# A change to a kernel

A Trainium2 kernel in raw Bass. Each change is traced through the code before it is run; then its result is given, and at the end why.

## The kernel

This version passes the check below. Parts that the changes do not touch are left out, as marked.

~~~python
from contextlib import ExitStack
import concourse.bass as bass
from concourse import mybir
F32 = mybir.dt.float32
BF16 = mybir.dt.bfloat16
I32 = mybir.dt.int32
U32 = mybir.dt.uint32
ALU = mybir.AluOpType
ACT = mybir.ActivationFunctionType
AX_X = mybir.AxisListType.X
P = 128
ALPHA = 0.2
NEG_INF = -9e15
EPS = 1e-5
FAR = 1 << 20
def graph_attention_and_routed_experts(nc, x, adj, W, a_1, a_2, a_12, W_1, W_2, gate_w, gate_b, w1, b1, w2, b2,
                                       gamma, beta, out):
    G, N, D = x.shape
    TPG = N // P
    TILES = G * TPG
    TOK = G * N
    E, _, F = w1.shape
    FC = F // P
    K = 2
    assert D == P and N == 512 and FC == 2 and E == 16
    META = 2
    ROW = D + META
    BIN = TOK + P
    PAD_ROW = E * BIN
# ... lines 30 to 45 stand in the diff
    results = nc.dram_tensor("expert_results", (TOK * K, D), F32, kind="Internal").ap()
    with ExitStack() as ctx:
        def sb(name, shape, dt=F32):
            return ctx.enter_context(nc.sbuf_tensor(name, shape, dt))
        def sem(name):
            return ctx.enter_context(nc.semaphore(name))
        bank = [ctx.enter_context(nc.psum_tensor(f"bank{i}", [P, 512], F32)) for i in range(8)]
        ident = sb("ident", [P, P])
# ... lines 54 to 57 left out
        bin_start = sb("bin_start", [P, E])
        tile_no = sb("tile_no", [P, XC])
# ... lines 60 to 79 left out
        b2_all = sb("b2_all", [P, E * D])
        gamma_all = sb("gamma_all", [P, D])
        beta_all = sb("beta_all", [P, D])
        x_sb = sb("x_sb", [P, TILES, D])
        token2 = sb("token2", [P, K, TILES], U32)
        row_min = sb("row_min", [P, TPG])
        row_sum = sb("row_sum", [P, TILES])
        gap = sb("gap", [P, TPG])
        gate_exp = sb("gate_exp", [P, TPG])
        gate_sum = sb("gate_sum", [P, TPG])
        with ExitStack() as graph_only:
            adj_sb = graph_only.enter_context(nc.sbuf_tensor("adj_sb", [P, TPG, N], I32))
            no_edge = graph_only.enter_context(nc.sbuf_tensor("no_edge", [P, TPG, N], BF16))
# ... lines 93 to 99 stand in the diff
        vh = sb("vh", [P, 2, TPG, 2 * D])
        probT = sb("probT", [P, 2, N])
        z = sb("z", [P, TPG, D])
        z_exp = sb("z_exp", [P, TPG, D])
        rinv = sb("rinv", [P, TPG])
        bn = sb("bn", [P, 2 * TPG, 6])
# ... lines 106 to 109 left out
        row_out = sb("row_out", [P, RB, K, TPG, ROW])
        slots = sb("slots", [P, RB, TPG, K], U32)
        x2T = sb("x2T", [P, N])
        logit = sb("logit", [P, TPG, E])
        top = sb("top", [P, TPG, 8])
# ... lines 115 to 135 stand in the diff
        hidT = sb("hidT", [P, NB, F])
        y = sb("y", [P, XS, D])
# ... lines 138 to 144 stand in the diff
        s_b1, s_b1_cols = sem("b1_transposed"), sem("b1_cols_copied")
        s_wt, s_wt_sb = sem("setup_matmul_done"), sem("setup_copied")
        s_x, s_adj = [sem(f"x_loaded_{u}") for u in range(3)], sem("adj_loaded")
        s_mask = sem("mask_made")
# ... lines 149 to 166 left out
        s_tab, s_tab_done, s_pad = sem("table_steps"), sem("table_made"), sem("padding_written")
        s_diag, s_spread = sem("table_diagonals_made"), sem("table_spread")
        s_padrow = sem("pad_tile_written")
        s_xg = [sem(f"tokens_loaded_{u}") for u in range(XS)]
        s_tx, s_xgt = sem("xgT_done"), sem("xgT_copied")
        s_mm1, s_hr = sem("hidden_done"), sem("hidden_relu_made")
        s_w1 = [sem(f"expert_w1_loaded_{u}") for u in range(WS)]
        s_mm2, s_y = sem("expert_out_done"), sem("expert_out_made")
        s_sc = [sem(f"results_scattered_{u}") for u in range(XS)]
        s_gap, s_gexp, s_biased = sem("gap_made"), sem("gate_exp_made"), sem("bias_added")
# ... lines 177 to 184 stand in the diff
            if not isinstance(value, int) or value > 0:
                eng.wait_ge(s, value)
        def settle(eng):
            eng.sem_inc(s_settled[eng.engine.name], 1)
        def tiles_of(array, k):
            return array[:, k * TPG:(k + 1) * TPG] if isinstance(k, int) else array[:, bass.ds(k * TPG, TPG)]
        def xg_of(k):
# ... lines 192 to 198 stand in the diff
        class Steps:
            def __init__(self, eng, s, turn, each, done=0):
                self.eng, self.s, self.turn, self.each, self.n = eng, s, turn, each, done
            def did(self, ins):
                ins.then_inc(self.s, 1)
                self.n += 1
            def wait(self):
                self.eng.wait_ge(self.s, self.turn * self.each + self.n)
            def end(self):
                assert self.n == self.each, (self.n, self.each)
        def turns(body, after=3):
# ... lines 210 to 221 left out
        class TileNumbers:
# ... lines 223 to 225 left out
            def fetch(self, k):
                if k >= TURNS or k in self.held:
                    return
                old = self.held.pop(k - 2, None)
                if old is not None:
                    for r in old[1]:
                        self.eng.free_register(r)
                self.held[k] = int_registers(self.eng, self.table, k * TU, TU, self.high)
            def of(self, t):
                self.fetch(t // TU)
                return self.held[t // TU][0][t % TU]
# ... lines 237 to 249 stand in the diff
        LATE = 5
        GATE_STEPS, SLOT_STEPS = 3, 3
# ... lines 252 to 257 stand in the diff
            x_v = x.rearrange("g (i p) d -> g p i d", p=P)
            adj_v = adj.rearrange("g (i p) j -> g p i j", p=P)
            def bcast(v, n):
                return v.rearrange("(a n) -> a n", a=1).to_broadcast((P, n))
            def load_x(g):
                sp.dma_start(xg_of(g), x_v[g]).then_inc(s_x[g % 3], 16)
            def load_adj(g):
                wait_for(sp, s_mask, g)
                sp.dma_start(adj_sb[:, :, :], adj_v[g]).then_inc(s_adj, 16)
            load_x(0)
            sp.dma_start(a2_sb[:, :], a_2).then_inc(s_first_w, 16)
            sp.dma_start(a1_sb[:, :], a_1).then_inc(s_first_w, 16)
            load_adj(0)
            load_x(1)
            sp.dma_start(gate_sb[:, :], gate_w).then_inc(s_gate_w, 16)
            sp.dma_start(gate_bias[:, :], bcast(gate_b, E)).then_inc(s_gate_w, 16)
            load_x(2)
            for g in range(1, G):
# ... lines 276 to 278 left out
                if g == 2:
                    sp.dma_start(b1_rows[:, :], b1.rearrange("e (c p) -> (e c) p", p=P)).then_inc(s_late, 16)
                    sp.dma_start(gamma_all[:, :], bcast(gamma, D)).then_inc(s_late, 16)
                    sp.dma_start(beta_all[:, :], bcast(beta, D)).then_inc(s_late, 16)
                if g == 3:
                    sp.dma_start(w2_sb[:, :].rearrange("p (a d) -> p a d", d=D),
                                 w2.rearrange("e (c p) d -> p (e c) d", p=P)).then_inc(s_late, 16)
                if g == 4:
                    sp.dma_start(b2_all[:, :], bcast(b2.rearrange("e d -> (e d)"), E * D)).then_inc(s_late, 16)
            sp.wait_ge(s_const, 1)
            sp.dma_start(bins[PAD_ROW:PAD_ROW + P, :], pad_rows[:, :]).then_inc(s_padrow, 16)
            sp.wait_ge(s_padrow, 16)
            sp.wait_ge(s_tab, 1)
            at, regs = int_registers(sp, base_i, 0, E // 2, PAD_ROW)
            for e in range(E // 2):
                sp.dma_start(bins[bass.ds(at[e], P), :], pad_rows[:, :]).then_inc(s_pad, 16)
            free_registers(sp, regs)
            sp.wait_ge(s_tab_done, 1)
# ... lines 297 to 334 stand in the diff
            nc.gpsimd.memset(ident[:, :], 0.0)
            nc.gpsimd.memset(before_bf[:, :], 1.0)
            nc.gpsimd.memset(ones_bf[:, :], 1.0)
            nc.gpsimd.memset(ones[:, :], 1.0)
# ... lines 339 to 341 left out
            nc.gpsimd.memset(pad_rows[:, D:D + 1].bitcast(U32), FAR)
            nc.gpsimd.affine_select(ident[:, :], ident[:, :], [[-1, P]], ALU.not_equal, 1.0, base=0,
                                    channel_multiplier=1)
            nc.gpsimd.affine_select(before_bf[:, :], before_bf[:, :], [[1, P]], ALU.is_gt, 0.0, base=0,
                                    channel_multiplier=-1).then_inc(s_early, 1)
            pool.wait_ge(s_early, 2)
            nc.gpsimd.tensor_copy(ident_bf[:, :], ident[:, :])
            nc.gpsimd.iota(expert_no[:, :], [[1, E]], base=0, channel_multiplier=0,
# ... lines 350 to 360 stand in the diff
                nc.gpsimd.tensor_scalar(var_eps[:, o:o + TPG], mv[:, o:o + TPG, 1:2].rearrange("p a b -> p (a b)"), EPS,
                                        None, ALU.add).then_inc(s_pow[o // TPG], 1)
                pool.wait_ge(s_pow[o // TPG], n)
                if o == 0:
                    wait_for(pool, s_feat, n - 1)
                nc.gpsimd.tensor_tensor(rstd[:, o:o + TPG], var_eps[:, o:o + TPG], half[:, o:o + TPG],
                                        ALU.pow).then_inc(done, 1)
# ... lines 368 to 398 left out
                    after_masked(k, 3)
                    scatter_row(k - 4, 3, 0)
                    after_prob(k, 3)
                    scatter_row(k - 4, 3, 1)
# ... lines 403 to 429 stand in the diff
            act.dma_start(a12_sb[:, :], a_12).then_inc(s_first_w, 16)
            act.preload_act_table(ACT.Exp)
            act.dma_start(W21[:, 0:D], W_2).then_inc(s_gnn_w, 16)
            act.dma_start(W21[:, D:2 * D], W_1).then_inc(s_gnn_w, 16)
# ... lines 434 to 447 left out
            def relu(k, i):
                act.wait_ge(s_s, k * TPG + i + 1)
                nc.scalar.activation(relu4[:, i % 2, :], bank[i % 2][:, :], ACT.Relu, scale=4.0).then_inc(s_relu, 1)
# ... lines 451 to 467 left out
            def features_copy(g, b):
                act.wait_ge(s_ft, g + 1)
                nc.scalar.activation(featT[:, b, :], bank[4][:, :], ACT.Identity, bias=ones[:, 0:1]).then_inc(s_ft_sb, 1)
            def queries_copy(g, b):
# ... lines 472 to 474 left out
                nc.scalar.activation(qT[:, b, :], bank[5][:, :], ACT.Identity, bias=u1[:, :]).then_inc(s_qt_sb, 1)
# ... lines 476 to 478 left out
            def features(g):
                act.wait_ge(s_fshift, g + 1)
                wait_for(act, s_ft, g)
                for c in range(TPG):
                    last = nc.scalar.activation(feat[:, c, :], x_sb[:, g * TPG + c, :], ACT.Identity,
                                                bias=feat_shift[:, c:c + 1], scale=rstd[:, c:c + 1])
                last.then_inc(s_feat, 1)
# ... lines 486 to 528 left out
            at, regs = int_registers(act, base_i, E // 2, E // 2, PAD_ROW)
            for e in range(E // 2):
                act.dma_start(bins[bass.ds(at[e], P), :], pad_rows[:, :]).then_inc(s_pad, 16)
            free_registers(act, regs)
            act.wait_ge(s_tab_done, 1)
# ... lines 534 to 539 stand in the diff
                nc.scalar.copy(xgT[:, t % NB, :], xT_of(t)).then_inc(s_xgt, 1)
            def hidden_relu(t):
                e = experts.of(t)
                act.wait_ge(s_mm1, t + 1)
                wait_for(act, s_mm2, t - NB + 1)
                for c in range(FC):
# ... lines 546 to 566 stand in the diff
            pe.wait_ge(s_const, 1)
            pe.wait_ge(s_first_w, 16 * 4)
            nc.tensor.transpose(bank[0][:, 0:P], W_sb[:, :], ident[:, :])
            nc.tensor.transpose(bank[0][:, P:2 * P], a12_sb[:, :], ident[:, :]).then_inc(s_wt, 1)
            pe.wait_ge(s_wt_sb, 2)
            mm(bank[1][:, 0:D], a12T[:, :], WT[:, :], start=True, stop=True)
            mm(bank[1][:, D:D + 1], WT[:, :], a1_sb[:, :], start=True, stop=True)
            mm(bank[1][:, D + 1:D + 2], WT[:, :], a2_sb[:, :], start=True, stop=True).then_inc(s_wt, 1)
            pe.wait_ge(s_wt_sb, 3)
            mm(bank[2][:, 0:D], WT[:, :], C_sb[:, :], start=True, stop=True).then_inc(s_wt, 1)
# ... lines 577 to 579 left out
            mm(bank[1][:, 2 * D:2 * D + 1], ones[:, :], u1[:, :], start=True, stop=True).then_inc(s_wt, 1)
            pe.wait_ge(s_M, 3)
            mm(bank[0][:, 0:1], M_sb[:, :], ones[:, 0:1], start=True, stop=True).then_inc(s_wt, 1)
            def prob_transposes(g, i):
                pe.wait_ge(s_exp, g * TPG + i + 1)
                wait_for(pe, s_pto if i % 2 else s_pte, g * 2 + i // 2)
                for c in range(TPG):
                    last = nc.tensor.transpose(bank[2 + i % 2][:, c * P:(c + 1) * P], prob[:, i, c * P:(c + 1) * P],
                                               ident[:, :])
                last.then_inc(s_pt, 1)
            def scores(k, b, i):
# ... lines 591 to 595 left out
                mm(bank[i % 2][:, :], qT[:, b, i * P:(i + 1) * P], featT[:, b, :], start=False, stop=True).then_inc(s_s, 1)
            def values(g, b, i):
# ... lines 598 to 601 left out
                for c in range(TPG):
                    last = mm(bank[6][:, i * P:(i + 1) * P], probT[:, i % 2, c * P:(c + 1) * P], vh[:, b, c, 0:D],
                              start=(c == 0), stop=(c == TPG - 1))
                last.then_inc(s_pv, 1)
            def ranks(g):
                pe.wait_ge(s_member, g + 1)
                for a in range(TPG + 1):
                    o = bank[7][:, E * (a + 1):E * (a + 2)]
                    for c in range(a):
                        last = mm(o, ones_bf[:, :], member[:, c, :], start=(c == 0), stop=(a == TPG and c == a - 1))
                    if a < TPG:
                        last = mm(o, before_bf[:, :], member[:, a, :], start=(a == 0), stop=True)
                last.then_inc(s_rank, 1)
            def features_products(k, b):
# ... lines 616 to 619 left out
                for i in range(TPG):
                    last = mm(bank[4 + i // 2][:, (i % 2) * 2 * D:(i % 2 + 1) * 2 * D],
                              featT[:, b, i * P:(i + 1) * P], W21[:, :], start=True, stop=True)
                    if i % 2:
                        last.then_inc(s_hv, 1)
            def rows_transposes(g):
                pe.wait_ge(s_x2n, g + 1)
                wait_for(pe, s_slot, g)
                for c in range(TPG):
                    last = nc.tensor.transpose(bank[7][:, c * P:(c + 1) * P], row_out[:, g % RB, 0, c, 0:D], ident[:, :])
                last.then_inc(s_x2t, 1)
            def logits(g):
# ... lines 632 to 634 left out
                for c in range(TPG):
                    last = mm(bank[7][:, E * (c + 1):E * (c + 2)], x2T[:, c * P:(c + 1) * P], gate_sb[:, :],
                              start=True, stop=True)
                last.then_inc(s_logit, 1)
            def features_transposes(g):
                pe.wait_ge(s_feat, g + 1)
                wait_for(pe, s_hv_sb, 2 * g - 1)
                for i in range(TPG):
                    last = nc.tensor.transpose(bank[4][:, i * P:(i + 1) * P], feat[:, i, :], ident[:, :])
                last.then_inc(s_ft, 1)
            def queries(g, b):
                pe.wait_ge(s_ft_sb, g + 1)
                wait_for(pe, s_hv_sb, 2 * g)
                mm(bank[5][:, :], M_sb[:, :], featT[:, b, :], start=True, stop=True).then_inc(s_qt, 1)
# ... lines 649 to 683 left out
            pe.wait_ge(s_late, 16 * LATE)
            nc.tensor.transpose(bank[1][:, 0:E * FC], b1_rows[:, :], ident[0:E * FC, 0:E * FC]).then_inc(s_b1, 1)
            pe.wait_ge(s_diag, 1)
            for j in range(2):
                last = mm(bank[0][:, j * XT:(j + 1) * XT], ones[0:XP, :], diag[0:XP, j, :], start=True, stop=True)
            last.then_inc(s_spread, 1)
            pe.wait_ge(s_tab_done, 1)
            pe.wait_ge(s_b1_cols, 1)
# ... lines 692 to 698 stand in the diff
                pe.wait_ge(s_w1[t % WS], 16 * (t // WS + 1))
                for c in range(FC):
                    m1 = mm(hidden_of(t, c), w1_cur[:, t % WS, c * P:(c + 1) * P], xgT[:, t % NB, :], start=True, stop=True)
                m1.then_inc(s_mm1, 1)
            def second(t):
                e = experts.of(t)
                pe.wait_ge(s_hr, t + 1)
                for c in range(FC):
# ... lines 707 to 728 stand in the diff
            def xt(k, i):
                t = k * TPG + i
                return x_sb[:, t, :] if isinstance(t, int) else x_sb[:, bass.ds(t, 1), :].rearrange("p a d -> p (a d)")
            def mask(k):
                dve.wait_ge(s_adj, 16 * (k + 1))
                wait_for(dve, s_s, k * TPG)
                V.tensor_scalar(no_edge[:, :, :], adj_sb[:, :, :], 0.0, NEG_INF, ALU.is_le, ALU.mult).then_inc(s_mask, 1)
            def stats(k, o, s_stats, s_made):
                settle(dve)
                for i in range(TPG):
                    last = V.bn_stats(bn[:, o + i, :], xt(k, i))
                last.then_inc(s_stats, 1)
                dve.wait_ge(s_stats, k + 1)
                settle(dve)
                for i in range(TPG):
                    last = V.bn_aggr(mv[:, o + i, :], bn[:, o + i, :])
                last.then_inc(s_made, 1)
            V.memset(mv[:, :, :], 1.0).then_inc(s_bn, 1)
            dve.wait_ge(s_bn, 1)
            def scores(k, i):
# ... lines 749 to 751 left out
                V.tensor_tensor_reduce(prob[:, i, :], bank[i % 2][:, :], relu4[:, i % 2, :], -ALPHA, 3e38,
                                       ALU.add, ALU.min, row_min[:, i:i + 1]).then_inc(s_em, 1)
# ... lines 754 to 758 left out
            def elu_parts(g, b):
# ... lines 760 to 762 left out
                zs.wait()
                for i in range(TPG):
                    last = V.scalar_tensor_tensor(out=z[:, i, :], in0=bank[6][:, i * P:(i + 1) * P],
                                                  scalar=rinv[:, i:i + 1], in1=vh[:, b, i, D:2 * D], op0=ALU.mult,
                                                  op1=ALU.add)
                last.then_inc(s_z, 1)
            def elu_sum(g):
# ... lines 770 to 774 left out
                zs.wait()
                zs.did(V.scalar_tensor_tensor(out=xg_of(g), in0=z_exp[:, :, :], scalar=1.0, in1=xg_of(g),
                                              op0=ALU.min, op1=ALU.add))
                zs.wait()
                zs.end()
            def feature_shift(g):
                dve.wait_ge(s_rs1, g + 1)
                wait_for(dve, s_feat, g)
                V.scalar_tensor_tensor(out=feat_shift[:, :], in0=mv[:, 0:TPG, 0:1].rearrange("p a b -> p (a b)"), scalar=-1.0,
                                       in1=rstd[:, 0:TPG], op0=ALU.mult, op1=ALU.mult).then_inc(s_fshift, 1)
            def rows(g):
                dve.wait_ge(s_rs2, g + 1)
                bin_wait(dve, g - RB)
                for i in range(TPG):
                    last = V.tensor_scalar(row_out[:, g % RB, 0, i, 0:D], xt(g, i), mv[:, TPG + i, 0:1],
                                           rstd[:, TPG + i:TPG + i + 1], ALU.subtract, ALU.mult)
                last.then_inc(s_x2n, 1)
            def query_weights():
                dve.wait_ge(s_wt_sb, 5)
                dve.wait_ge(s_wt, 3)
                V.tensor_reduce(M_rows[:, 0:1], bank[2][:, 0:D], AX_X, ALU.add).then_inc(s_M, 1)
                dve.wait_ge(s_M, 1)
                V.tensor_scalar(M_rows[:, 1:2], M_rows[:, 0:1], u2[:, 0:1], -1.0 / D, ALU.subtract, ALU.mult).then_inc(s_M, 1)
                dve.wait_ge(s_M, 2)
                V.tensor_scalar(M_sb[:, :], bank[2][:, 0:D], M_rows[:, 1:2], None, ALU.add).then_inc(s_M, 1)
            def query_bias():
                dve.wait_ge(s_wt, 4)
                V.scalar_tensor_tensor(out=u1[:, :], in0=bank[1][:, 2 * D:2 * D + 1], scalar=-1.0 / D, in1=u1[:, :],
                                       op0=ALU.mult, op1=ALU.add).then_inc(s_u1, 1)
# ... lines 804 to 807 left out
                V.tensor_tensor(u1[:, :], u1[:, :], bank[0][:, 0:1], ALU.subtract).then_inc(s_u1, 1)
# ... lines 809 to 850 left out
            def gate(g):
# ... lines 852 to 857 left out
                s.wait()
                settle(dve)
                for i in range(TPG):
                    last = V.max(top[:, i, :], logit[:, i, :])
                s.did(last)
                s.wait()
# ... lines 864 to 867 left out
                V.tensor_tensor(gap[:, :], top[:, :, 1:2].rearrange("p a b -> p (a b)"),
                                top[:, :, 0:1].rearrange("p a b -> p (a b)"), ALU.subtract).then_inc(s_gap, 1)
                dve.wait_ge(s_gap, g + 1)
                s.did(V.tensor_tensor(onehot[:, :, :].rearrange("p (a k) e -> p a k e", k=K),
                                      expert_no[:, :].rearrange("p (a k e) -> p a k e", a=1, k=1).to_broadcast((P, TPG, K, E)),
                                      top_no[:, :, 0:K].rearrange("p a (k e) -> p a k e", e=1).to_broadcast((P, TPG, K, E)),
                                      ALU.is_equal))
                s.wait()
                oh = onehot[:, :, :].rearrange("p (a k) e -> p a k e", k=K)
                V.tensor_tensor(member[:, :, :], oh[:, :, 0, :], oh[:, :, 1, :], ALU.add).then_inc(s_member, 1)
                s.end()
            def slot(g):
# ... lines 880 to 886 stand in the diff
                              token2[:, :, g * TPG:(g + 1) * TPG])
                s.wait()
# ... lines 889 to 895 stand in the diff
                V.tensor_tensor(row_out[:, r, 1, :, D + 1:D + 2].rearrange("p a b -> p (a b)"), gate_exp[:, :],
                                row_out[:, r, 0, :, D + 1:D + 2].rearrange("p a b -> p (a b)"), ALU.mult)
                with nc.allow_low_precision(reason="summed in float32; row numbers are whole"):
                    V.tensor_reduce(slots[:, r, :, :].rearrange("p a k -> p (a k)"), picked[:, :, :], AX_X,
# ... lines 900 to 939 stand in the diff
                for c in range(XC):
                    last = V.tensor_scalar(diag[0:XP, j, c * XP:(c + 1) * XP], ident[0:XP, 0:XP], col[0:XP, 2 + j, c:c + 1],
# ... lines 942 to 1000 stand in the diff
    import numpy as _np
    import concourse.bacc as _bacc
    from concourse import mybir as _mybir
    from concourse.bass_utils import run_bass_kernel_spmd as _run
# ... lines 1005 to 1014 left out
~~~

## The check

Each version is built for the chip and then run in the instruction-level simulator with its race detector on. The run must end, and the outputs must be finite and agree with the reference within bounds. A version can fail by a data race, a semaphore race, a deadlock, NaN or inf, wrong values, a read of memory that it has not written, or a refusal by the build. The simulator fills memory that was never written with NaN and refuses most reads of bytes that still belong to an earlier tile.

## Change 1, to the kernel above

~~~diff
--- before.py
+++ after.py
@@ -30,16 +30,16 @@
     TU = 16
     XS = 16
     WS = 12
-    NB = 8
+    NB = 6
+    WF = 8
     XT = TOK * K // P + E
+    NT = XT - 1
     XC = 2
-    XB = 8
+    SEG = G * E
     XP = XT // XC
     assert XT % TU == 0
     TURNS = XT // TU
-    assert 2 * (TURNS - 1) == G
     YB = 4
-    OB = 4
     VB = 4
     RB = 4
     bins = nc.dram_tensor("expert_bins", (PAD_ROW + P, ROW), F32, kind="Internal").ap()
@@ -93,7 +93,6 @@
             relu4 = graph_only.enter_context(nc.sbuf_tensor("relu4", [P, 2, N], F32))
             prob = graph_only.enter_context(nc.sbuf_tensor("prob", [P, TPG, N], F32))
         yy = sb("yy", [P, YB, TPG, K * D])
-        outn = sb("outn", [P, OB, TPG, D])
         feat = sb("feat", [P, TPG, D])
         featT = sb("featT", [P, 2, N])
         qT = sb("qT", [P, 2, N])
@@ -115,21 +114,27 @@
         top_no = sb("top_no", [P, TPG, 8], U32)
         onehot = sb("onehot", [P, TPG * K, E])
         member = sb("member", [P, TPG, E], BF16)
-        base = sb("base", [P, E])
+        base = sb("base", [P, G + 1, E])
         place = sb("place", [P, TPG, E])
         picked = sb("picked", [P, TPG * K, E])
         base_i = sb("base_i", [P, E], I32)
-        cnt = sb("cnt", [P, E])
-        cnt_i = sb("cnt_i", [P, E], I32)
-        ntile_i = sb("ntile_i", [P, E], I32)
+        cnt_i = sb("cnt_i", [P, G, E], I32)
+        ntile_i = sb("ntile_i", [P, G, E], I32)
+        ntile = sb("ntile", [P, G + 1, E])
         PADC = 8
-        scan = [sb(f"scan{i}", [P, PADC + E]) for i in range(2)]
-        passed = sb("passed", [P, XC, E])
-        passed_ends = sb("passed_ends", [P, XC, E])
+        scan = [sb(f"scan{i}", [P, G + 1, PADC + E]) for i in range(2)]
+        grown = sb("grown", [P, G, E])
+        seg_end = sb("seg_end", [P, 1 + SEG])
+        seg_skip = sb("seg_skip", [P, G, E])
+        seg_row = sb("seg_row", [P, SEG + 1])
+        row_step = sb("row_step", [P, SEG])
+        passed = sb("passed", [P, XC, SEG])
+        passed_rows = sb("passed_rows", [P, XC, SEG])
         col = sb("col", [P, 4, XC])
         diag = sb("diag", [P, 2, XT])
         first_row_i = sb("first_row_i", [P, XT], I32)
         expert_i = sb("expert_i", [P, XT], I32)
+        segment_i = sb("segment_i", [P, XT], I32)
         xg = sb("xg", [P, XS, ROW])
         xgT = sb("xgT", [P, NB, P])
         w1_cur = sb("w1_cur", [P, WS, F])
@@ -138,7 +143,6 @@
         final_mv = sb("final_mv", [P, VB, TPG, 2])
         final_var = sb("final_var", [P, VB, TPG])
         final_rstd = sb("final_rstd", [P, VB, TPG])
-        shift = sb("shift", [P, VB, TPG])
         s_early, s_gnn_w, s_late, s_const = sem("early_made"), sem("gnn_weights_loaded"), sem("late_loaded"), sem("constants_made")
         s_first_w, s_gate_w = sem("first_weights_loaded"), sem("gate_weights_loaded")
         s_M, s_u1, s_W21 = sem("query_weights_made"), sem("query_bias_steps"), sem("product_weights_centred")
@@ -177,8 +181,7 @@
         s_yy = [sem(f"results_loaded_{u}") for u in range(YB)]
         s_fvar = sem("final_var_made")
         s_sum, s_fs, s_beta = sem("tokens_summed"), sem("final_stats"), sem("beta_added")
-        s_shift = sem("final_shift_made")
-        s_fg, s_fmv, s_frs, s_fn, s_fo = sem("gamma_used"), sem("final_var"), sem("final_rstd"), sem("final_normed"), sem("final_made")
+        s_centred, s_fmv, s_frs, s_fo = sem("final_centred"), sem("final_mean_var"), sem("final_rstd"), sem("final_made")
         s_out = sem("out_stored")
         s_settled = {name: sem(f"waited_{name}") for name in ("Pool", "DVE")}
         def wait_for(eng, s, value):
@@ -192,7 +195,7 @@
             return x_sb[:, k * TPG:(k + 1) * TPG, :] if isinstance(k, int) else x_sb[:, bass.ds(k * TPG, TPG), :]
         res_v = results.rearrange("(g i p k) d -> g p i (k d)", g=G, p=P, k=K)
         def load_results(eng, g):
-            eng.dma_start(yy[:, g % YB, :, :], res_v[g]).then_inc(s_yy[g % YB], 16)
+            eng.dma_start(yy[:, g % YB, :, :], res_v[G - 1 - g]).then_inc(s_yy[g % YB], 16)
         def tile_at(array, k, i):
             t = k * TPG + i
             return array[:, bass.ds(t, 1)] if not isinstance(t, int) else array[:, t:t + 1]
@@ -237,13 +240,21 @@
             def ahead(self, t):
                 if t % TU == TU // 2:
                     self.fetch(t // TU + 1)
-        LAG = 3
+        LAG = 2
+        LOAD_AT, SUM_AT, STATS_AT, CENTRE_AT, RSTD_AT, FINAL_AT, STORE_AT = 38, 41, 38, 39, 33, 42, 52
+        def graph_at(t, first):
+            return (t - first) // 8 if t >= first and (t - first) % 8 == 0 and (t - first) // 8 < G else None
+        def not_finished(t):
+            done = (t - E - 7) // 8 + 1 if t >= E + 7 else 0
+            return (G - done) * TPG * P * K
         def xT_of(t):
             return bank[t % NB][:, 0:P]
         def hidden_of(t, c):
             return bank[t % NB][:, (1 + c) * P:(2 + c) * P]
         def out_psum(t):
             return bank[t % NB][:, 3 * P:3 * P + D]
+        def sums_of(g):
+            return bank[NB + g % 2][:, :]
         def free_registers(eng, regs):
             for r in regs:
                 eng.free_register(r)
@@ -252,6 +263,8 @@
         def bin_wait(eng, g):
             if g >= 0:
                 eng.wait_ge(s_bin[g % RB], 16 * K * TPG * (g // RB + 1))
+        def load_expert(eng, e, t):
+            eng.dma_start(w1_cur[:, t % WS, :], w1[bass.ds(e, 1)].rearrange("a p f -> p (a f)")).then_inc(s_w1[t % WS], 16)
         block = ctx.enter_context(nc.Block())
         @block.sync
         def _(sp):
@@ -297,38 +310,43 @@
             starts = TileNumbers(sp, first_row_i, PAD_ROW)
             experts = TileNumbers(sp, expert_i, E - 1)
             def load_w1(t):
-                e = experts.of(t)
                 wait_for(sp, s_mm1, t - WS + 1)
-                sp.dma_start(w1_cur[:, t % WS, :], w1[bass.ds(e, 1)].rearrange("a p f -> p (a f)")).then_inc(s_w1[t % WS], 16)
-            for t in range(WS):
-                load_w1(t)
+                load_expert(sp, experts.of(t), t)
             starts.fetch(0)
+            experts.fetch(0)
+            out_v = out.rearrange("g (i p) d -> g p i d", p=P)
+            def store(g):
+                sp.wait_ge(s_fo, g + 1)
+                sp.dma_start(out_v[g], xg_of(g)).then_inc(s_out, 16)
+            def load_sums(g):
+                wait_for(sp, s_sum, g - YB + 1)
+                load_results(sp, g)
             sp.wait_ge(s_pad, 16 * E)
             for g in range(G - RB, G):
                 bin_wait(sp, g)
-            for t in range(XT):
+            for t in range(NT):
                 row = starts.of(t)
                 wait_for(sp, s_sc[t % XS], 16 * (t // XS))
                 sp.dma_start(xg[:, t % XS, :], bins[bass.ds(row, P), :]).then_inc(s_xg[t % XS], 16)
-                if t >= WS:
+                if t >= WF:
                     load_w1(t)
+                if graph_at(t, LOAD_AT) is not None:
+                    load_sums(graph_at(t, LOAD_AT))
+                if graph_at(t, STORE_AT) is not None:
+                    store(graph_at(t, STORE_AT))
                 starts.ahead(t)
                 experts.ahead(t)
-            for u in range(XS):
-                sp.wait_ge(s_sc[u], 16 * (XT // XS))
-            out_v = out.rearrange("g (i p) d -> g p i d", p=P)
-            for g in range(YB):
-                load_results(sp, g)
-            for g in range(G):
-                if g + YB < G:
-                    sp.wait_ge(s_sum, g + 1)
-                    load_results(sp, g + YB)
-                if g >= 3:
-                    sp.wait_ge(s_fo, g - 2)
-                    sp.dma_start(out_v[g - 3], xg_of(g - 3)).then_inc(s_out, 16)
-            for g in range(G - 3, G):
-                sp.wait_ge(s_fo, g + 1)
-                sp.dma_start(out_v[g], xg_of(g)).then_inc(s_out, 16)
+            loaded = (NT - 1 - LOAD_AT) // 8 + 1
+            stored = (NT - 1 - STORE_AT) // 8 + 1
+            first = NT - XS
+            for g in range(loaded, G):
+                for t in range(first, 8 * g + E + 7):
+                    sp.wait_ge(s_sc[t % XS], 16 * (t // XS + 1))
+                first = 8 * g + E + 7
+                load_sums(g)
+                store(stored + g - loaded)
+            for g in range(stored + G - loaded, G):
+                store(g)
             sp.wait_ge(s_out, 16 * G)
         @block.gpsimd
         def _(pool):
@@ -350,11 +368,12 @@
                            allow_small_or_imprecise_dtypes=True)
             nc.gpsimd.iota(bin_start[:, :], [[BIN, E]], base=0, channel_multiplier=0,
                            allow_small_or_imprecise_dtypes=True)
-            nc.gpsimd.iota(base[:, :], [[BIN, E]], base=0, channel_multiplier=0,
+            nc.gpsimd.iota(base[:, 0, :], [[BIN, E]], base=0, channel_multiplier=0,
                            allow_small_or_imprecise_dtypes=True)
             nc.gpsimd.iota(tile_no[:, :], [[XP, XC]], base=0, channel_multiplier=1,
                            allow_small_or_imprecise_dtypes=True)
-            nc.gpsimd.iota(token2[:, :, :], [[1, K], [K * P, TILES]], base=0, channel_multiplier=K).then_inc(s_const, 1)
+            nc.gpsimd.iota(token2[:, :, :].rearrange("p k (g i) -> p k g i", g=G), [[1, K], [-K * N, G], [K * P, TPG]],
+                           base=K * N * (G - 1), channel_multiplier=K).then_inc(s_const, 1)
             def rstds(o, n, made, done):
                 pool.wait_ge(made, n)
                 settle(pool)
@@ -403,27 +422,19 @@
             turns(body, 4)
             def scatter_results(t):
                 pool.wait_ge(s_y, t + 1)
-                nc.gpsimd.indirect_dma_start(results, bass.IndirectOffsetOnAxis(ap=xg[:, t % XS, D:D + 1].bitcast(U32), axis=0),
-                                             y[:, t % XS, :], None, bounds_check=TOK * K - 1,
+                nc.gpsimd.indirect_dma_start(results[0:not_finished(t), :],
+                                             bass.IndirectOffsetOnAxis(ap=xg[:, t % XS, D:D + 1].bitcast(U32), axis=0),
+                                             y[:, t % XS, :], None, bounds_check=not_finished(t) - 1,
                                              oob_is_err=False).then_inc(s_sc[t % XS], 16)
-            for t in range(XT):
-                scatter_results(t)
             def final_power(g):
                 pool.wait_ge(s_fvar, g + 1)
                 nc.gpsimd.tensor_tensor(final_rstd[:, g % VB, :], final_var[:, g % VB, :], half[:, 0:TPG], ALU.pow).then_inc(s_frs, 1)
-            def gamma_product(g):
-                pool.wait_ge(s_fn, g + 1)
-                nc.gpsimd.tensor_tensor(outn[:, g % OB, :, :], outn[:, g % OB, :, :],
-                                        gamma_all[:, :].rearrange("p (a d) -> p a d", a=1).to_broadcast((P, TPG, D)),
-                                        ALU.mult).then_inc(s_fg, 1)
-            pool.wait_ge(s_late, 16 * LATE)
-            for g in range(G + 1):
-                if g < G:
-                    final_power(g)
-                if g >= 1:
-                    if g < G:
-                        pool.wait_ge(s_shift, g + 1)
-                    gamma_product(g - 1)
+            for t in range(NT):
+                scatter_results(t)
+                if graph_at(t, RSTD_AT) is not None:
+                    final_power(graph_at(t, RSTD_AT))
+            for g in range((NT - 1 - RSTD_AT) // 8 + 1, G):
+                final_power(g)
         @block.scalar
         def _(act):
             act.dma_start(W_sb[:, :], W).then_inc(s_first_w, 16)
@@ -534,6 +545,8 @@
             act.wait_ge(s_late, 16 * LATE)
             act.wait_ge(s_b1_cols, 1)
             experts = TileNumbers(act, expert_i, E - 1)
+            for t in range(WF):
+                load_expert(act, experts.of(t), t)
             def x_copy(t):
                 act.wait_ge(s_tx, t + 1)
                 wait_for(act, s_mm1, t - NB + 1)
@@ -546,21 +559,12 @@
                     r = nc.scalar.activation(hidT[:, t % NB, c * P:(c + 1) * P], hidden_of(t, c), ACT.Relu,
                                              bias=b1_cols[:, bass.ds(e * FC + c, 1)])
                 r.then_inc(s_hr, 1)
-            for step in range(XT + LAG):
+            for step in range(NT + LAG):
                 if step >= LAG:
                     hidden_relu(step - LAG)
                     experts.ahead(step - LAG)
-                if step < XT:
+                if step < NT:
                     x_copy(step)
-            def normalise(g):
-                act.wait_ge(s_shift, g + 1)
-                wait_for(act, s_fo, g - OB + 1)
-                for i in range(TPG):
-                    r = nc.scalar.activation(outn[:, g % OB, i, :], bank[4 + g % 4][:, i * P:(i + 1) * P], ACT.Identity,
-                                             bias=shift[:, g % VB, i:i + 1], scale=final_rstd[:, g % VB, i:i + 1])
-                r.then_inc(s_fn, 1)
-            for g in range(G):
-                normalise(g)
         @block.tensor
         def _(pe):
             mm = nc.tensor.matmul
@@ -692,7 +696,7 @@
             experts = TileNumbers(pe, expert_i, E - 1)
             def x_transpose(t):
                 pe.wait_ge(s_xg[t % XS], 16 * (t // XS + 1))
-                wait_for(pe, s_biased, t - NB + 1)
+                wait_for(pe, s_y, t - NB + 1)
                 nc.tensor.transpose(xT_of(t), xg[:, t % XS, 0:D], ident[:, :]).then_inc(s_tx, 1)
             def first(t):
                 pe.wait_ge(s_xgt, t + 1)
@@ -707,22 +711,25 @@
                     m2 = mm(out_psum(t), hidT[:, t % NB, c * P:(c + 1) * P],
                             w2_sb[:, bass.ds((e * FC + c) * D, D)], start=(c == 0), stop=(c == FC - 1))
                 m2.then_inc(s_mm2, 1)
-            for step in range(XT + 2 * LAG):
+            def sums(g):
+                pe.wait_ge(s_yy[g % YB], 16 * (g // YB + 1))
+                wait_for(pe, s_fo, g - 1)
+                for j in range(K):
+                    last = mm(sums_of(g).rearrange("p (a d) -> p a d", a=TPG), ident[:, :],
+                              yy[:, g % YB, :, j * D:(j + 1) * D], start=(j == 0), stop=(j == K - 1))
+                last.then_inc(s_sum, 1)
+            for step in range(NT + 2 * LAG):
                 if 0 <= step - 2 * LAG:
                     second(step - 2 * LAG)
                     experts.ahead(step - 2 * LAG)
-                if 0 <= step - LAG < XT:
+                if 0 <= step - LAG < NT:
                     first(step - LAG)
-                if step < XT:
+                if step < NT:
                     x_transpose(step)
-            pe.wait_ge(s_biased, XT)
-            for g in range(G):
-                pe.wait_ge(s_yy[g % YB], 16 * (g // YB + 1))
-                wait_for(pe, s_fn, g - 3)
-                for j in range(K):
-                    last = mm(bank[4 + g % 4][:, :].rearrange("p (a d) -> p a d", a=TPG), ident[:, :],
-                              yy[:, g % YB, :, j * D:(j + 1) * D], start=(j == 0), stop=(j == K - 1))
-                last.then_inc(s_sum, 1)
+                if graph_at(step, SUM_AT) is not None:
+                    sums(graph_at(step, SUM_AT))
+            for g in range((NT + 2 * LAG - 1 - SUM_AT) // 8 + 1, G):
+                sums(g)
         @block.vector
         def _(dve):
             V = nc.vector
@@ -880,7 +887,7 @@
                 s, r = Steps(dve, s_slots, g, SLOT_STEPS), g % RB
                 dve.wait_ge(s_rank, g + 1)
                 s.did(V.tensor_tensor(place[:, :, :], bank[7][:, E:(TPG + 1) * E].rearrange("p (a e) -> p a e", a=TPG),
-                                      base[:, :].rearrange("p (a e) -> p a e", a=1).to_broadcast((P, TPG, E)), ALU.add))
+                                      base[:, g:g + 1, :].to_broadcast((P, TPG, E)), ALU.add))
                 dve.wait_ge(s_gexp, g + 1)
                 V.tensor_scalar(gate_sum[:, :], gate_exp[:, :], 1.0 / K, 1.0 / K, ALU.mult, ALU.add)
                 V.tensor_copy(row_out[:, r, :, :, D:D + 1].rearrange("p j a b -> p j (a b)").bitcast(U32),
@@ -889,7 +896,7 @@
                 V.tensor_tensor(picked[:, :, :].rearrange("p (a k) e -> p a k e", k=K),
                                 onehot[:, :, :].rearrange("p (a k) e -> p a k e", k=K),
                                 place[:, :, :].rearrange("p a (k e) -> p a k e", k=1).to_broadcast((P, TPG, K, E)), ALU.mult)
-                s.did(V.tensor_tensor(base[:, :], base[:, :], bank[7][:, (TPG + 1) * E:(TPG + 2) * E], ALU.add))
+                s.did(V.tensor_tensor(base[:, g + 1, :], base[:, g, :], bank[7][:, (TPG + 1) * E:(TPG + 2) * E], ALU.add))
                 s.wait()
                 s.did(V.reciprocal(row_out[:, r, 0, :, D + 1:D + 2].rearrange("p a b -> p (a b)"), gate_sum[:, :]))
                 s.wait()
@@ -900,40 +907,59 @@
                                     ALU.add).then_inc(s_slot, 1)
                 s.end()
             dve.wait_ge(s_const, 1)
+            V.memset(scan[0][:, :, :], 0.0)
+            V.memset(scan[1][:, :, :], 0.0)
+            V.memset(ntile[:, 0, :], 0.0)
+            V.memset(seg_end[:, 0:1], 0.0)
+            V.memset(seg_row[:, SEG:SEG + 1], float(FAR))
             turns(body)
+            def add_beta(g):
+                V.scalar_tensor_tensor(out=xg_of(g), in0=xg_of(g), scalar=-1.0,
+                                       in1=beta_all[:, :].rearrange("p (a d) -> p a d", a=1).to_broadcast((P, TPG, D)),
+                                       op0=ALU.add, op1=ALU.add).then_inc(s_beta, 1)
             tb = Steps(dve, s_tab, 0, 999)
             dve.wait_ge(s_b1, 1)
             V.tensor_copy(b1_cols[:, :], bank[1][:, 0:E * FC]).then_inc(s_b1_cols, 1)
             dve.wait_ge(s_slots, G * SLOT_STEPS)
-            tb.did(V.tensor_copy(base_i[:, :], base[:, :]))
-            tb.did(V.tensor_tensor(cnt[:, :], base[:, :], bin_start[:, :], ALU.subtract))
-            tb.wait()
-            tb.did(V.tensor_scalar(cnt_i[:, :], cnt[:, :], float(P - 1), None, ALU.add))
-            tb.did(V.memset(scan[0][:, :], 0.0))
-            tb.did(V.memset(scan[1][:, :], 0.0))
-            tb.wait()
-            tb.did(V.tensor_scalar(ntile_i[:, :], cnt_i[:, :], 7, None, ALU.logical_shift_right))
-            tb.wait()
-            tb.did(V.tensor_copy(scan[0][:, PADC:], ntile_i[:, :]))
+            dve.wait_ge(s_late, 16 * LATE)
+            tb.did(V.tensor_copy(base_i[:, :], base[:, G, :]))
+            starts_of = bin_start[:, :].rearrange("p (a e) -> p a e", a=1).to_broadcast((P, G, E))
+            tb.did(V.scalar_tensor_tensor(out=cnt_i[:, :, :], in0=base[:, 1:, :], scalar=float(P - 1), in1=starts_of,
+                                          op0=ALU.add, op1=ALU.subtract))
+            tb.wait()
+            tb.did(V.tensor_scalar(ntile_i[:, :, :], cnt_i[:, :, :], 7, None, ALU.logical_shift_right))
+            tb.wait()
+            tb.did(V.tensor_copy(scan[0][:, 1:, PADC:], ntile_i[:, :, :]))
+            tb.did(V.tensor_copy(ntile[:, 1:, :], ntile_i[:, :, :]))
             for n, by in enumerate((1, 2, 4, 8)):
                 tb.wait()
                 a, b = scan[n % 2], scan[1 - n % 2]
-                tb.did(V.tensor_tensor(b[:, PADC:], a[:, PADC:], a[:, PADC - by:PADC + E - by], ALU.add))
-            tb.wait()
-            ends = scan[0][:, PADC:].rearrange("p (a e) -> p a e", a=1).to_broadcast((P, XC, E))
-            tb.did(V.tensor_tensor(passed[:, :, :], ends,
-                                   tile_no[:, :].rearrange("p (a e) -> p a e", e=1).to_broadcast((P, XC, E)), ALU.is_le))
-            tb.wait()
-            tb.did(V.tensor_reduce(col[:, 0, :], passed[:, :, :], AX_X, ALU.add))
-            tb.did(V.tensor_tensor(passed_ends[:, :, :], passed[:, :, :], ends, ALU.mult))
-            tb.wait()
-            tb.did(V.tensor_reduce(col[:, 1, :], passed_ends[:, :, :], AX_X, ALU.max))
-            tb.did(V.tensor_scalar(col[:, 3, :], col[:, 0, :], float(E - 1), None, ALU.min))
-            tb.wait()
-            tb.did(V.tensor_tensor(col[:, 1, :], tile_no[:, :], col[:, 1, :], ALU.subtract))
-            tb.did(V.tensor_scalar(col[:, 2, :], col[:, 0, :], float(BIN), None, ALU.mult))
-            tb.wait()
-            tb.did(V.scalar_tensor_tensor(out=col[:, 2, :], in0=col[:, 1, :], scalar=float(P), in1=col[:, 2, :],
+                tb.did(V.tensor_tensor(b[:, 1:, PADC:], a[:, 1:, PADC:], a[:, 1:, PADC - by:PADC + E - by], ALU.add))
+            tb.wait()
+            upto = scan[0][:, :, PADC:]
+            tb.did(V.tensor_tensor(grown[:, :, :], upto[:, 1:, :], upto[:, 0:G, :], ALU.subtract))
+            tb.wait()
+            tb.did(V.tensor_tensor(seg_end[:, 1:].rearrange("p (g e) -> p g e", g=G), grown[:, :, :],
+                                   scan[0][:, 0:G, PADC + E - 1:PADC + E].to_broadcast((P, G, E)), ALU.add))
+            tb.wait()
+            tb.did(V.tensor_tensor(seg_skip[:, :, :], ntile[:, 0:G, :],
+                                   seg_end[:, 0:SEG].rearrange("p (g e) -> p g e", g=G), ALU.subtract))
+            tb.did(V.tensor_tensor(passed[:, :, :],
+                                   seg_end[:, 1:].rearrange("p (a s) -> p a s", a=1).to_broadcast((P, XC, SEG)),
+                                   tile_no[:, :].rearrange("p (a s) -> p a s", s=1).to_broadcast((P, XC, SEG)), ALU.is_le))
+            tb.wait()
+            tb.did(V.scalar_tensor_tensor(out=seg_row[:, 0:SEG].rearrange("p (g e) -> p g e", g=G), in0=seg_skip[:, :, :],
+                                          scalar=float(P), in1=starts_of, op0=ALU.mult, op1=ALU.add))
+            tb.did(V.tensor_reduce(col[:, 3, :], passed[:, :, :], AX_X, ALU.add))
+            tb.wait()
+            tb.did(V.tensor_tensor(row_step[:, :], seg_row[:, 1:], seg_row[:, 0:SEG], ALU.subtract))
+            tb.wait()
+            tb.did(V.tensor_tensor(passed_rows[:, :, :], passed[:, :, :],
+                                   row_step[:, :].rearrange("p (a s) -> p a s", a=1).to_broadcast((P, XC, SEG)), ALU.mult))
+            tb.wait()
+            tb.did(V.tensor_reduce(col[:, 1, :], passed_rows[:, :, :], AX_X, ALU.add))
+            tb.wait()
+            tb.did(V.scalar_tensor_tensor(out=col[:, 2, :], in0=tile_no[:, :], scalar=float(P), in1=col[:, 1, :],
                                           op0=ALU.mult, op1=ALU.add))
             tb.wait()
             for j in range(2):
@@ -942,59 +968,72 @@
                                            None, ALU.mult)
             last.then_inc(s_diag, 1)
             dve.wait_ge(s_spread, 1)
-            tb.did(V.tensor_copy(expert_i[:, :], bank[0][:, XT:2 * XT]))
-            V.tensor_scalar(first_row_i[:, :], bank[0][:, 0:XT], float(PAD_ROW), None, ALU.min).then_inc(s_tab_done, 1)
-            dve.wait_ge(s_late, 16 * LATE)
+            tb.did(V.tensor_copy(segment_i[:, :], bank[0][:, XT:2 * XT]))
+            V.tensor_scalar(first_row_i[:, :], bank[0][:, 0:XT], float(PAD_ROW), None, ALU.min)
+            tb.wait()
+            V.tensor_scalar(expert_i[:, :], segment_i[:, :], E - 1, None, ALU.bitwise_and).then_inc(s_tab_done, 1)
+            for g in range(G):
+                add_beta(g)
             dve.wait_ge(s_tab_done, 1)
             experts = TileNumbers(dve, expert_i, E - 1)
             def out_of(t):
                 e, v = experts.of(t), t % XS
                 dve.wait_ge(s_mm2, t + 1)
+                V.tensor_tensor(out_psum(t), out_psum(t), b2_all[:, bass.ds(e * D, D)], ALU.add).then_inc(s_biased, 1)
                 wait_for(dve, s_sc[v], 16 * (t // XS))
-                V.tensor_tensor(y[:, v, :], out_psum(t), b2_all[:, bass.ds(e * D, D)], ALU.add).then_inc(s_biased, 1)
                 dve.wait_ge(s_biased, t + 1)
-                V.scalar_tensor_tensor(out=y[:, v, :], in0=y[:, v, :], scalar=xg[:, v, D + 1:D + 2], in1=xg[:, v, 0:D],
+                V.scalar_tensor_tensor(out=y[:, v, :], in0=out_psum(t), scalar=xg[:, v, D + 1:D + 2], in1=xg[:, v, 0:D],
                                        op0=ALU.mult, op1=ALU.add).then_inc(s_y, 1)
-            def add_beta(g):
-                V.scalar_tensor_tensor(out=xg_of(g), in0=xg_of(g), scalar=-1.0,
-                                       in1=beta_all[:, :].rearrange("p (a d) -> p a d", a=1).to_broadcast((P, TPG, D)),
-                                       op0=ALU.add, op1=ALU.add).then_inc(s_beta, 1)
-            for t in range(XT):
-                out_of(t)
-                experts.ahead(t)
-                if t % XB == XB // 2 and t // XB < G:
-                    add_beta(t // XB)
             def final_stats(g):
                 dve.wait_ge(s_sum, g + 1)
                 for i in range(TPG):
-                    r = V.bn_stats(bn[:, i, :], bank[4 + g % 4][:, i * P:(i + 1) * P])
+                    r = V.bn_stats(bn[:, i, :], sums_of(g)[:, i * P:(i + 1) * P])
                 r.then_inc(s_fs, 1)
-            def final_shift(g):
-                dve.wait_ge(s_frs, g + 1)
-                V.scalar_tensor_tensor(out=shift[:, g % VB, :], in0=final_mv[:, g % VB, :, 0:1].rearrange("p a b -> p (a b)"),
-                                       scalar=-1.0, in1=final_rstd[:, g % VB, :], op0=ALU.mult,
-                                       op1=ALU.mult).then_inc(s_shift, 1)
             def final_variance(g):
                 dve.wait_ge(s_fs, g + 1)
                 for i in range(TPG):
                     r = V.bn_aggr(final_mv[:, g % VB, i, :], bn[:, i, :])
                 r.then_inc(s_fmv, 1)
+            def variance_eps(g):
                 dve.wait_ge(s_fmv, g + 1)
                 V.tensor_scalar(final_var[:, g % VB, :], final_mv[:, g % VB, :, 1:2].rearrange("p a b -> p (a b)"), K * K * EPS,
                                 None, ALU.add).then_inc(s_fvar, 1)
+            def centre(g):
+                for i in range(TPG):
+                    o = sums_of(g)[:, i * P:(i + 1) * P]
+                    r = V.scalar_tensor_tensor(out=o, in0=o, scalar=final_mv[:, g % VB, i, 0:1], in1=gamma_all[:, :],
+                                               op0=ALU.subtract, op1=ALU.mult)
+                r.then_inc(s_centred, 1)
             def final_sum(g):
-                dve.wait_ge(s_fg, g + 1)
-                V.tensor_tensor(xg_of(g), outn[:, g % OB, :, :], xg_of(g), ALU.add).then_inc(s_fo, 1)
+                dve.wait_ge(s_frs, g + 1)
+                dve.wait_ge(s_centred, g + 1)
+                for i in range(TPG):
+                    r = V.scalar_tensor_tensor(out=xt(g, i), in0=sums_of(g)[:, i * P:(i + 1) * P],
+                                               scalar=final_rstd[:, g % VB, i:i + 1], in1=xt(g, i), op0=ALU.mult, op1=ALU.add)
+                r.then_inc(s_fo, 1)
             dve.wait_ge(s_beta, G)
-            for g in range(G + 3):
-                if g < G:
+            for t in range(NT):
+                out_of(t)
+                experts.ahead(t)
+                if graph_at(t, STATS_AT) is not None:
+                    final_stats(graph_at(t, STATS_AT))
+                    final_variance(graph_at(t, STATS_AT))
+                    variance_eps(graph_at(t, STATS_AT))
+                if graph_at(t, CENTRE_AT) is not None:
+                    centre(graph_at(t, CENTRE_AT))
+                if graph_at(t, FINAL_AT) is not None:
+                    final_sum(graph_at(t, FINAL_AT))
+            begun = (NT - 1 - STATS_AT) // 8 + 1
+            centred = (NT - 1 - CENTRE_AT) // 8 + 1
+            ended = (NT - 1 - FINAL_AT) // 8 + 1
+            for g in range(ended, G):
+                if g >= begun:
                     final_stats(g)
-                if 1 <= g <= G:
-                    final_shift(g - 1)
-                if g < G:
                     final_variance(g)
-                if 2 <= g < G + 2:
-                    final_sum(g - 2)
+                    variance_eps(g)
+                if g >= centred:
+                    centre(g)
+                final_sum(g)
 _INS = ["x", "adj", "L0_gnn_W", "L0_gnn_a_1", "L0_gnn_a_2", "L0_gnn_a_12", "L0_gnn_W_1", "L0_gnn_W_2", "L0_ffn_gate_w",
         "L0_ffn_gate_b", "L0_ffn_w1", "L0_ffn_b1", "L0_ffn_w2", "L0_ffn_b2", "L0_ffn_gamma", "L0_ffn_beta"]
 def kernel(**inputs):
~~~

### Trace

1. The diff, in order.
   - Constants: NB 8→6, WF=8, NT=XT-1, SEG=G*E. XB and OB go.
   - Buffers: `outn` and `shift` removed. `base`, `scan`, `cnt_i`, `ntile_i`, `passed` reshaped; segment arrays added.
   - Semaphores: `s_shift`, `s_fg`, `s_fn` go; `s_centred` comes.
   - `load_results` reads `res_v[G - 1 - g]`; `token2` is reversed by graph.
   - LAG 3→2; the `*_AT` schedule; `sums_of` uses banks 6 and 7.
   - SP: loads and stores interleaved with the expert tiles. Pool: scatters with a shrinking bound, final powers interleaved.
   - ACT: first eight w1 loads, no `normalise`. PE: `s_y` instead of `s_biased`, `sums` interleaved.
   - DVE: segment table, `add_beta` earlier, bias added in PSUM, new final chain.

2. Sizes. G is not printed. XT = 8G+16, and XP = XT/2 must fit the 128 partitions of `diag[0:XP]`, so G ≤ 30. Take G=16: XT=144, NT=143, SEG=256. Do 143 tiles suffice? 16384 rows are 128 full tiles, and rounding 16 bins up adds at most 15, as the fractions sum to a whole number. 143 holds.

3. Segment table. A segment (g,e) holds the tiles that bin e gains in graph g. `grown` is the difference of two prefix sums; `seg_end` adds the tiles of all earlier graphs. `seg_row` = 128·(ntile_before − seg_start) + bin start. Since `passed` is monotone, the sum of `passed * row_step` telescopes to `seg_row[passed count] - seg_row[0]`, and `seg_row[0]` is 0. Past the end it gives FAR, clipped by `min` PAD_ROW. Values stay near 1.07 million, below 2^24. `expert_i = segment_i & 15` gives e. Four doubling steps end in `scan[0]`, the array read. The memsets before `turns` precede later DVE instructions whose increments are waited on, and those instructions complete behind them. The arithmetic closes.

4. Results ordering. Are graph g's rows all written before the load? Graphs up to g fill at most 8(g+1)+15 tiles, that is 0 to 8g+22. The load at t=38+8g follows `wait_for(sp, s_sc[t % XS], 16 * (t // XS))`, which covers tile 22+8g; earlier tiles were waited on at earlier t. `not_finished(8g+23)` is (G-g-1)*1024 rows, just below graph g's reversed rows. Tail: `loaded` = 14, `first` = 127; graph 14 waits for tiles 127 to 134, graph 15 for 135 to 142. No scatter overlaps a load.

5. Expert pipeline. Bank t%6 is reused by `x_transpose(t)` after `s_y` ≥ t-5, so tile t-6 has left it. PE at step s needs tile s-6, whose `second` was issued at step s-2. No cycle. DVE's in-place PSUM add is followed by `dve.wait_ge(s_biased, t + 1)`. The w1 slots: ACT fills 0 to 7 after `s_tab_done`, SP fills 8 on; slot 0 is refilled at t=12 only after `s_mm1` ≥ 1.

6. Final chain. For graph 0, PE sums at step 41, after the SP load at t=38. DVE asks at tile 38, which needs `second(38)` at step 42. Pool stops after scatter 33 for `s_fvar`, while DVE at tile 38 waits itself for scatter 22, and through PE's `x_transpose(41)` for scatter 25. `sums(g)` waits for `s_fo` ≥ g-1, freeing bank 6+g%2. `centre` follows the `s_fmv` wait in `variance_eps`, and `final_sum` waits for `s_centred` and `s_frs`. No deadlock appears.

7. What did the removed `outn` occupy? `with ExitStack() as graph_only:` allocates `adj_sb` 4·512·4 = 8192 B, `no_edge` 4096 B, `relu4` 2·512·4 = 4096 B, `prob` 4·512·4 = 8192 B: 24576 B per partition. The block then closes, at build time, and frees these bytes for the tensors allocated next. The instructions using the four are emitted later.

8. Before, the next tensors were `yy`, 4·4·256·4 = 16384 B, and `outn`, 4·4·128·4 = 8192 B. Together they take exactly 24576 B. Both are used only after the graph phase, so the overlay was harmless.

9. After, `yy` covers offsets 0 to 16384, that is `adj_sb`, `no_edge` and `relu4`. `outn` no longer covers `prob` at 16384 to 24576. What lands there? `feat` (4·128·4 = 2048 B) lies on `prob[:, 0, :]`; `featT` (4096 B) on `prob[:, 1, :]` and `prob[:, 2, :]`; the first half of `qT` on `prob[:, 3, :]`. All three are live in the graph phase.

10. Does anything order those accesses? PE reads `featT[:, b, :]` for every i in `mm(bank[i % 2][:, :], qT[:, b, i * P:(i + 1) * P], featT[:, b, :]`. DVE writes `prob[:, i, :]` in its `scores`. For b=0, DVE's write of `prob[:, 1, :]` overwrites `featT[:, 0, :]`, which PE still reads for i=2 and 3. Bank reuse makes i=2 depend on DVE's row 0 at bank 0, not on row 1. DVE's row 1 follows only PE's i=1. Neither printed dependency puts PE's i=2 before DVE's row 1. The wait lines inside `scores` are left out, but DVE holding row 1 until PE's i=3 is impossible, as i=3 needs bank 1, which row 1 empties.

11. So even with every wait in place, i=3 reads a `featT` already overwritten for b=0, and i=2 races it. ACT's `feat` writes, gated by `s_fshift` and `s_ft`, likewise meet `prob[:, 0, :]` used by DVE and PE. The race detector sees this from the first graph, before output values are compared. Wrong values are the fallback.

12. Remaining places: `add_beta` rewrites `x_sb` after all slots are made and after the `s_late` wait; its readers on ACT are behind the chain that led to the slots. The full space total cannot be formed from the printed lines.

13. Weighing: schedule and table hold, but deleting `outn` shifts `feat`, `featT` and `qT` onto `prob`. It rests on freed bytes being reused, which the exact 24576 B match supports. The forecast is a data race in SBUF in the graph phase, ahead of wrong values.

Verdict before the run: it fails with a data race (chance of passing: 10 in 100).

### Result

The version failed with a data race.

~~~text
RaceCondition: Single-core race (core 0)
WRITE(prob) without proper synchronization with prior op READ(featT) which is PE instruction #19, but this WRITE is only synchronized with PE instructions through #18.
Prior Instruction I-7728 :  PE Matmult wait:S[product_weights_centred]>=1 out=[dt.float32@bank4_set:[[512, 128], [1, 256]]] in=[dt.float32@W21_set:[[256, 128], [1, 256]], dt.float32@featT_set:[[1024, 128], [1, 128]]] start_tensor_calc=True stop_tensor_calc=True tile_size=(128, 128) tile_position=(0, 0) 
Current Instruction I-13456 : DVE TENSOR_TENSOR_REDUCE_ADD_MIN out=[dt.float32@prob_set+512:[[2048, 128], [1, 512]], dt.float32@row_min_set+1:[[4, 128], [1, 1]]] in=[dt.float32@bank1_set:[[512, 128], [1, 512]], dt.float32@relu4_set+512:[[1024, 128], [1, 512]], 300000000000000000000000000000000000000, -0.2] isa_opcode=174 verify=True op_name=TENSOR_TENSOR_REDUCE_ADD_MIN rd1_en=True subdim=0 shape=CustomDveShape.TTSS imm2=0.0 row=1 perf_max=0 stateful=False 
~~~

## Trying a fix

Steps 9 and 10 found this. `prob_set+512` is DVE's row 1, on `featT[:, 0, :]`; PE #19, writing bank4, is a `features_products` matmul, a nearer reader than step 10's. `y` takes `outn`'s 8192 bytes and is used only by experts.

~~~diff
--- before.py
+++ after.py
@@ -94,4 +94,5 @@
             prob = graph_only.enter_context(nc.sbuf_tensor("prob", [P, TPG, N], F32))
         yy = sb("yy", [P, YB, TPG, K * D])
+        y = sb("y", [P, XS, D])
         feat = sb("feat", [P, TPG, D])
         featT = sb("featT", [P, 2, N])
@@ -140,5 +141,4 @@
         w1_cur = sb("w1_cur", [P, WS, F])
         hidT = sb("hidT", [P, NB, F])
-        y = sb("y", [P, XS, D])
         final_mv = sb("final_mv", [P, VB, TPG, 2])
         final_var = sb("final_var", [P, VB, TPG])
~~~

`yy` and `y` fill 16384 + 8192 = 24576 bytes, so `feat`, `featT` and `qT` start past `prob`. DVE first writes `y` after `s_mm2`, behind the whole graph phase on PE and ACT. The move adds no byte to the total. What remains is a fault hidden behind the first race, in the table, the interleaved sums or left-out lines; the trace found the schedule sound, so passing is likely. Chance of passing: 84 in 100.

The patched version passed the check.

The run confirms that the patched version passes with `yy` and `y` over the freed 24576 bytes; it was not run on a chip. The patch cures the fault by placement: it adds no wait, and gives up no overlap and no line of the change. It rests on sizes that match, so a smaller `YB` or `XS`, or a tensor placed between the two, could bring the overlay back.

## Why change 1 failed

The deciding rule is the code's own allocation order: bytes freed when `graph_only` closes during the build go to the tensors allocated next, although the instructions that use the scope's tensors are emitted later. The Trainium skill's architecture page adds that engines run in parallel unless a semaphore orders them. Before the change, the graph phase needed no wait for this overlay: `yy` and `outn` filled the space and were used only after it.

A chip would likely be harmed: live `featT` data would be overwritten (not run).

The trace in hindsight. The cause was reached; steps 7 to 10 decided it, and they hold. Step 10 followed the `scores` matmuls as readers, whereas the reported reader is the `W21` product in `features_products`; both read `featT`. Step 7's reuse of freed bytes was an inference from a matching total, which the result then confirmed. Step 12 could form no space total; the patched version only moves `y` within the same allocation, and it builds. As it passes with the schedule untouched, the segment table, shrinking bounds and interleaved final chain of steps 3 to 6 hold in the simulator, and the check found no second fault behind the race.

To carry over. When a change adds, moves, resizes or removes a buffer in or after a closed allocation scope, add up the freed bytes and see which later tensors now land on them, and whether those are live while the scope's own tensors are still in use.
